# A change to a kernel

A Trainium2 kernel in raw Bass. Each change is traced through the code before it is run; then its result is given, and at the end why.

## The inputs

From the reference program:

~~~python
kernel_name = 'mk_metaformer_d2_conv_nhwc256_r4_540b03'
~~~

The reference program's inputs, by name, type and shape:

~~~text
x: float32 [8, 32, 32, 64]
L0_conv_gamma: float32 []
L0_ffn_gate_w: float32 [64, 16]
L0_ffn_gate_b: float32 [16]
L0_ffn_w1: float32 [16, 64, 128]
L0_ffn_w2: float32 [16, 64, 128]
L0_ffn_w3: float32 [16, 128, 64]
L1_conv_kernel: float32 [3, 3, 64, 64]
L1_ffn_W_gat: float32 [64, 16]
L1_ffn_att_src: float32 [4, 4]
L1_ffn_att_dst: float32 [4, 4]
L1_ffn_b_gat: float32 [16]
L1_ffn_ln_gamma: float32 [16]
L1_ffn_ln_beta: float32 [16]
L1_ffn_W1: float32 [4, 64, 128]
L1_ffn_b1: float32 [4, 128]
L1_ffn_W2: float32 [4, 128, 64]
L1_ffn_b2: float32 [4, 64]
L1_ffn_edge_index: int32 [2, 262144]
~~~

## The kernel

This version passes the check below. Parts that the changes do not touch are left out, as marked.

~~~python
from contextlib import ExitStack
import concourse.bass as bass
from concourse import mybir
F32 = mybir.dt.float32
BF16 = mybir.dt.bfloat16
I32 = mybir.dt.int32
U32 = mybir.dt.uint32
ALU = mybir.AluOpType
ACT = mybir.ActivationFunctionType
X = mybir.AxisListType.X
P = 128
B, HW_, C = 8, 1024, 64
N = B * HW_
T = N // P
E = 262144
EC = E // P
# ... lines 17 to 20 left out
ROW = 24
HEADS, NE = 4, 4
Q = HEADS * (NE + 1)
FAR = -3.0e38
NONE = -1.0e30
class Steps:
    def __init__(self, engine, sem):
        self.engine, self.sem, self.n = engine, sem, 0
    def mark(self, ins):
        ins.then_inc(self.sem, 1)
        self.n += 1
        return self.n
    def link(self, ins):
        self.mark(ins)
        self.engine.wait_ge(self.sem, self.n)
# ... lines 36 to 38 left out
    def sb(self, name, shape, dt=F32):
        return self.ctx.enter_context(self.nc.sbuf_tensor(f"{self.phase}_{name}", shape, dt))
    def ps(self, name, shape):
        return self.ctx.enter_context(self.nc.psum_tensor(f"{self.phase}_{name}", shape, F32))
    def sem(self, name):
        return self.nc.alloc_semaphore(f"{self.phase}_{name}")
def wait_apart(engine, sem, value, spare):
    register, met, least = spare
# ... lines 47 to 49 left out
def constants(nc, edge_index, ident, p_sign, keys, zeros):
    with ExitStack() as ctx:
        a = Arena(nc, ctx, "constants")
        part = a.sb("part", [P, 1], I32)
# ... lines 54 to 58 left out
        steps = a.sem("key_steps")
# ... lines 60 to 62 left out
        def _(pool):
# ... lines 64 to 67 left out
            st.link(pool.iota(part[:, :], pattern=[[0, 1]], base=0, channel_multiplier=1))
            st.link(pool.memset(zeros[:, :], 0.0))
        @block.vector
        def _(dve):
            dve.wait_ge(made, 3)
            st = Steps(dve, signs)
            st.link(dve.tensor_scalar(part[:, :], part[:, :], 1, None, ALU.bitwise_and))
            st.link(dve.tensor_copy(bit[:, :], part[:, :]))
            st.mark(dve.tensor_scalar(p_sign[:, 0:1], bit[:, :], -2.0, 1.0, ALU.mult, ALU.add))
            st.link(dve.tensor_scalar(p_sign[:, 1:2], bit[:, :], 2.0, -1.0, ALU.mult, ALU.add))
            st = Steps(dve, steps)
# ... lines 79 to 94 left out
class Sort:
    ROUND = 4 * P
    ROUNDS = EC // ROUND
    STAGES = range(12, 19)
    def __init__(self, a, keys, p_sign):
        self.keys, self.p_sign, self.cur = keys, p_sign, 0
        self.steps = a.sem("sort_steps")
# ... lines 102 to 106 left out
    def start(self, dve):
        self.st = Steps(dve, self.steps)
# ... lines 109 to 111 left out
    def wait_written(self, dve):
        if self.st.n:
            dve.wait_ge(self.steps, self.st.n)
# ... lines 115 to 121 left out
    def exchange_first(self, dve, half, j, to, last=False):
        st = self.st
# ... lines 124 to 150 left out
        to = 1 - self.cur
# ... lines 152 to 166 left out
        to = 1 - self.cur if n % 2 or m < n - 2 else (2 if m == n - 2 else 0)
# ... lines 168 to 173 left out
    def turn_round(self, pe, bank, ident, stage, back, r, spare):
        if r == 0:
            wait_apart(pe, self.wanted, stage * 2 + back + 1, spare)
        before = (stage * 2 + back) * self.ROUNDS + r
        wait_apart(pe, self.copied, before + 1, spare)
        for t in range(4):
            at = r * self.ROUND + t * P
            ins = pe.transpose(bank[:, t * P:(t + 1) * P], self.keys[0][:, at:at + P], ident[:, :])
# ... lines 182 to 185 left out
def gather(pool, to, rows, index, done, bound=None):
    where = bass.IndirectOffsetOnAxis(ap=index, axis=0)
    if bound is None:
        pool.indirect_dma_start(to, None, rows, where).then_inc(done, 16)
    else:
        pool.indirect_dma_start(to, None, rows, where, bounds_check=bound, oob_is_err=False).then_inc(done, 16)
class Search:
    L = 64
    def __init__(self, nc, a, name, base, before, keys_dram, pivots_dram, ends_dram, ends_f, starts_f,
                 less, found=None):
        L = self.L
        self.nc, self.base, self.before, self.ends_dram = nc, base, before, ends_dram
# ... lines 198 to 200 left out
        self.bound = a.sb(name + "_bound", [P, T], I32)
        self.tops = a.sb(name + "_tops", [P, L])
# ... lines 203 to 205 left out
        self.at = a.sb(name + "_at", [P, T])
# ... lines 207 to 209 left out
        self.steps = a.sem(name + "_steps")
# ... lines 211 to 215 left out
    def load_tops(self, sp):
        with self.nc.allow_non_contiguous_dma(reason="a value per row"):
            tops = self.tables[0].rearrange("(i c) -> c i", c=self.L)[self.L - 1, :]
            sp.dma_start(self.tops[:, :], tops.partition_broadcast(P)).then_inc(self.tops_in, 16)
    def number(self, pool):
        pool.iota(self.node[:, :], pattern=[[P, T]], base=self.base + 1, channel_multiplier=1).then_inc(self.made, 1)
    def gathers(self, pool, n):
        pool.wait_ge(self.level, n + 1)
        for t in range(T):
            gather(pool, self.found[:, t, :], self.tables[n].rearrange("(r c) -> r c", c=self.L),
                   self.index[n][:, t:t + 1], self.rows_in[n])
    def count(self, dve, n):
        L, less, counts, at = self.L, self.less, self.counts, self.at
        if n == 0:
            self.st = Steps(dve, self.steps)
        st = self.st
        if n == 0:
            dve.wait_ge(self.made, 1)
            st.link(dve.tensor_scalar(self.bound[:, :], self.node[:, :], SRC_BITS, KEY_ONE, ALU.logical_shift_left,
                                      ALU.bitwise_or))
            dve.wait_ge(self.tops_in, 16)
            values = self.tops[:, :].unsqueeze(1).to_broadcast([P, T, L])
# ... lines 238 to 240 left out
        st.link(dve.tensor_tensor(less[:, :, :], values, per_channel(self.bound[:, :].bitcast(F32), L), ALU.is_lt))
        st.link(dve.tensor_reduce(counts[n][:, :], less[:, :, :], X, ALU.add))
        if n == 0:
            st.link(dve.tensor_scalar(at[:, :], counts[0][:, :], L - 1.0, None, ALU.min))
        elif n == 1:
            st.link(dve.tensor_scalar(counts[1][:, :], counts[1][:, :], L - 1.0, None, ALU.min))
            st.link(dve.scalar_tensor_tensor(at[:, :], at[:, :], float(L), counts[1][:, :], ALU.mult, ALU.add))
        if n < 2:
            dve.tensor_copy(self.index[n][:, :], at[:, :]).then_inc(self.level, 1)
        else:
            dve.scalar_tensor_tensor(self.ends_f[:, :], at[:, :], float(L), counts[2][:, :], ALU.mult, ALU.add)\
# ... lines 252 to 261 left out
def per_channel(v, n):
    return v.unsqueeze(2).to_broadcast([v.shape[0], v.shape[1], n])
class Norm:
    def __init__(self, a, name, groups, width, eps):
        self.groups, self.width, self.eps = groups, width, eps
        self.squares = a.sb(name + "_squares", [P, groups, width])
        self.mean = a.sb(name + "_mean", [P, groups])
        self.var = a.sb(name + "_var", [P, groups])
        self.root = a.sb(name + "_root", [P, groups])
        self.rstd = a.sb(name + "_rstd", [P, groups])
        self.var_ready = a.sem(name + "_var_ready")
        self.root_ready = a.sem(name + "_root_ready")
    def vector(self, dve, st, y, x, nth, y_ready, meanwhile=None):
        w = self.width
        st.link(dve.tensor_reduce(self.mean[:, :], x, X, ALU.add))
        st.link(dve.tensor_scalar(self.mean[:, :], self.mean[:, :], -1.0 / w, None, ALU.mult))
        st.link(dve.tensor_tensor(y, x, per_channel(self.mean[:, :], w), ALU.add))
        st.link(dve.tensor_tensor(self.squares[:, :, :], y, y, ALU.mult))
        st.link(dve.tensor_reduce(self.var[:, :], self.squares[:, :, :], X, ALU.add))
        dve.tensor_scalar(self.var[:, :], self.var[:, :], 1.0 / w, self.eps, ALU.mult, ALU.add)\
            .then_inc(self.var_ready, 1)
        if meanwhile is not None:
            meanwhile()
        dve.wait_ge(self.root_ready, nth + 1)
        st.link(dve.reciprocal(self.rstd[:, :], self.root[:, :]))
        dve.tensor_tensor(y, y, per_channel(self.rstd[:, :], w), ALU.mult).then_inc(y_ready, 1)
        dve.wait_ge(y_ready, nth + 1)
    def scalar(self, act, nth):
        act.wait_ge(self.var_ready, nth + 1)
        act.activation(self.root[:, :], self.var[:, :], ACT.Sqrt).then_inc(self.root_ready, 1)
class LoopSteps:
    def __init__(self, engine, sem, i, per):
        self.engine, self.sem, self.i, self.per, self.n = engine, sem, i, per, 0
    def mark(self, ins):
        ins.then_inc(self.sem, 1)
        self.n += 1
    def link(self, ins):
        self.mark(ins)
        self.engine.wait_ge(self.sem, self.i * self.per + self.n)
    def link_apart(self, ins, spare):
        self.mark(ins)
        wait_apart(self.engine, self.sem, self.i * self.per + self.n, spare)
    def end(self):
        assert self.n == self.per, (self.n, self.per)
def top_two(dve, st, a, name, values, G, K):
    order = a.sb(name + "_order", [P, K])
    pick = a.sb(name + "_pick", [P, G, K])
    rest = a.sb(name + "_rest", [P, G, K])
    best = a.sb(name + "_best", [P, G])
    masks = [a.sb(name + f"_mask{n}", [P, G, K]) for n in range(2)]
    tops = [a.sb(name + f"_top{n}", [P, G]) for n in range(2)]
    rank = order[:, :].unsqueeze(1).to_broadcast([P, G, K])
    for k in range(K):
        st.mark(dve.memset(order[:, k:k + 1], float(K - k)))
    for n in range(2):
        now = values if n == 0 else rest[:, :, :]
        st.link(dve.tensor_reduce(tops[n][:, :], now, X, ALU.max))
        st.link(dve.tensor_tensor(pick[:, :, :], now, per_channel(tops[n][:, :], K), ALU.is_equal))
        st.link(dve.tensor_tensor(pick[:, :, :], pick[:, :, :], rank, ALU.mult))
        st.link(dve.tensor_reduce(best[:, :], pick[:, :, :], X, ALU.max))
        st.link(dve.tensor_tensor(masks[n][:, :, :], rank, per_channel(best[:, :], K), ALU.is_equal))
# ... lines 323 to 333 stand in the diff
    st.mark(dve.tensor_tensor(masks[0][:, :, :], masks[0][:, :, :], per_channel(w[0][:, :], K), ALU.mult))
    st.link(dve.tensor_tensor(masks[1][:, :, :], masks[1][:, :, :], per_channel(w[1][:, :], K), ALU.mult))
    st.link(dve.tensor_tensor(out, masks[0][:, :, :], masks[1][:, :, :], ALU.add))
TB = T // B
def split_rows(dve, st, y, rough, parts, ready):
    for n in (1, 0):
        st.link(dve.tensor_copy(rough[:, :, :], y[:, :, :]))
        st.mark(dve.tensor_copy(parts[:, :, n, :], rough[:, :, :]))
        st.link(dve.tensor_tensor(y[:, :, :], y[:, :, :], rough[:, :, :], ALU.subtract))
    dve.tensor_copy(parts[:, :, 2, :], y[:, :, :]).then_inc(ready, 1)
def split_weights(dve, st, w, remainder, same, cross):
    st.link(dve.tensor_copy(same[0], w))
    st.link(dve.tensor_copy(cross[C:2 * C], w[C:2 * C]))
    st.link(dve.tensor_tensor(remainder, w, same[0], ALU.subtract))
    st.link(dve.tensor_copy(same[1], remainder))
    st.link(dve.tensor_tensor(cross[0:C], remainder[0:C], same[1][0:C], ALU.subtract))
class SplitWeights:
    def __init__(self, a, w1, w2):
        self.sources = (w1, w2)
        self.K, self.H = w1.shape[0], w1.shape[2]
        width = self.K * self.H
        self.w = [a.sb(f"w{n}", [P, width]) for n in range(2)]
        self.left = a.sb("left", [P, width])
        self.ws = [[a.sb(f"w{m}_part{n}", [P, width], BF16) for n in range(3)] for m in range(2)]
        self.loaded = a.sem("weights_in")
        self.parted = a.sem("weights_split")
    def load(self, act):
        for n, source in enumerate(self.sources):
            for half in range(2):
# ... lines 363 to 366 left out
        st = Steps(pool, self.parted)
        for w, parts in zip(self.w, self.ws):
            split_weights(pool, st, w[:, :], self.left[:, :], [parts[0][:, :], parts[1][:, :]], parts[2][:, :])
def attention(nc, x, gamma, x_sb, stacks, ident, sort, weights):
    with ExitStack() as ctx:
        a = Arena(nc, ctx, "attention")
        y = a.sb("y", [P, TB, C])
        y1 = a.sb("y1", [P, TB, C])
        parts = a.sb("parts", [P, TB, 3, C])
        rough = a.sb("rough", [P, TB, C], BF16)
        aT = a.sb("aT", [C, TB * P])
        gam = a.sb("gam", [P, 1])
        top = a.sb("top", [C, 1])
        probs = a.sb("probs", [C, C])
        total = a.sb("total", [C, 1])
        part = a.sb("part", [C, 1])
        gram = a.ps("gram", [C, 512])
        mix = a.ps("mix", [P, TB * C])
        turned = a.ps("turned", [C, TB * P])
        turned1 = [a.ps(f"turned1_{n}", [P, TB * P]) for n in range(2)]
        n0 = Norm(a, "n0", TB, C, 1e-6)
        n1 = Norm(a, "n1", TB, C, 1e-5)
        x_in = a.sem("x_in")
        gam_in = a.sem("gam_in")
        steps = a.sem("dve_steps")
# ... lines 392 to 396 left out
        exp_ready = a.sem("exp_ready")
        probs_ready = a.sem("probs_ready")
        mix_ready = a.sem("mix_ready")
        normed = a.sem("normed")
# ... lines 401 to 405 left out
        def _(sp):
            with nc.allow_non_contiguous_dma(reason="256 B rows"):
                sp.dma_start(x_sb[:, :, :], x.rearrange("b (t r) w c -> (r w) (b t) c", t=TB)).then_inc(x_in, 16)
            sp.dma_start(gam[:, :], gamma.to_broadcast([P, 1])).then_inc(gam_in, 16)
# ... lines 410 to 414 left out
        def _(dve):
# ... lines 416 to 418 left out
            for b in range(B):
                st = LoopSteps(dve, steps, b, 21)
                xb = x_sb[:, b * TB:(b + 1) * TB, :]
# ... lines 422 to 425 left out
                dve.tensor_reduce(top[:, :], gram[:, 0:C], X, ALU.max, negate=True).then_inc(shift_ready, 1)
                sort.early(dve)
                dve.wait_ge(exp_ready, b + 1)
                st.link(dve.reciprocal(part[:, :], total[:, :]))
                dve.tensor_scalar(probs[:, :], probs[:, :], part[:, 0:1], None, ALU.mult).then_inc(probs_ready, 1)
                sort.early(dve)
                dve.wait_ge(mix_ready, b + 1)
                st.link(dve.scalar_tensor_tensor(xb, mix[:, :].rearrange("p (t c) -> p t c", t=TB), gam[:, 0:1],
                                                 xb, ALU.mult, ALU.add))
                n1.vector(dve, st, y1[:, :, :], xb, b, normed, lambda: sort.early(dve))
# ... lines 436 to 440 left out
        def _(act):
            with act.Fori(0, B) as b:
# ... lines 443 to 446 left out
                act.activation(probs[:, :], gram[:, 0:C], ACT.Exp, bias=top[:, 0:1], accum_out=total[:, :])\
                    .then_inc(exp_ready, 1)
                n1.scalar(act, b)
                for n in range(2):
                    act.wait_ge(y1_turned, 2 * b + n + 1)
                    act.activation(stacks[n][:, bass.ds(b * TB * P, TB * P)], turned1[n][:, :], ACT.Copy)\
                        .then_inc(y1_copied, 1)
        @block.tensor
        def _(pe):
            spare = pe.alloc_register(f"pe_spare_{a.phase}"), gam_in, 16
            with pe.Fori(0, B) as b:
                pe.wait_ge(y_ready, b + 1)
                for t in range(TB):
                    ins = pe.matmul(gram[:, 0:C], y[:, t, :], y[:, t, :], start=(t == 0), stop=(t == TB - 1))
                ins.then_inc(gram_ready, 1)
                for t in range(TB):
# ... lines 463 to 466 left out
                for t in range(TB):
# ... lines 468 to 471 left out
                for n in range(2):
                    for t in range(TB):
# ... lines 474 to 476 left out
def gates(nc, gate_w, gate_b, stacks, weightsT, ident, sort):
    K = gate_w.shape[1]
    with ExitStack() as ctx:
# ... lines 480 to 485 left out
        gap, gap_exp = a.sb("gap", [P, T]), a.sb("gap_exp", [P, T])
# ... lines 487 to 494 left out
        steps = a.sem("gate_steps")
        gap_ready = a.sem("gap_ready")
# ... lines 497 to 523 left out
        def _(dve):
# ... lines 525 to 527 left out
            st = Steps(dve, steps)
            sort.early(dve, 4)
            dve.wait_ge(logits_ready, 1)
            bias = gb[:, :].unsqueeze(1).to_broadcast([P, 32, K])
# ... lines 532 to 534 left out
            dve.wait_ge(steps, st.n)
            masks, tops = top_two(dve, st, a, "gate", logits[:, :, :], T, K)
            two_weights(dve, st, a, "gate", dispatch[:, :, :], tops, masks, gap, gap_exp, gap_ready, gap_exp_ready)
            for n in range(2):
                st.link(dve.tensor_copy(rough[:, :, :], dispatch[:, :, :]))
                st.mark(dve.tensor_copy(parts[:, :, n, :], rough[:, :, :]))
                st.link(dve.tensor_tensor(dispatch[:, :, :], dispatch[:, :, :], rough[:, :, :], ALU.subtract))
# ... lines 542 to 544 left out
        def _(act):
            act.wait_ge(gap_ready, 1)
            act.activation(gap_exp[:, :], gap[:, :], ACT.Exp).then_inc(gap_exp_ready, 1)
# ... lines 548 to 550 left out
def experts(nc, weights, w3, x_sb, stacks, weightsT, ident, sort, keys, pivots, zeros, cleared):
    K, H, ws = weights.K, weights.H, weights.ws
    G = 4 * P
# ... lines 554 to 558 left out
    with ExitStack() as ctx:
# ... lines 560 to 588 left out
        def _(pe):
# ... lines 590 to 605 left out
            def rounds(stage, e, half):
                for back_turn, at in enumerate(TURN_AT):
                    if stage is not None and at <= e < at + sort.ROUNDS // 2:
                        sort.turn_round(pe, back, ident, stage, back_turn, 2 * (e - at) + half, spare)
            def group(g, first, turns=0, stage=None):
                tokens = [s[:, bass.ds(g * G, G)] for s in stacks]
                for e in range(K):
                    n = g * K + e
                    wait_apart(pe, h1_read, n + 1, spare)
                    for part in range(3):
                        ins = pe.matmul(h1[:, e % 2, :], ws[0][part][:, e * H:(e + 1) * H], tokens[part // 2],
                                        start=(part == 0), stop=(part == 2))
# ... lines 618 to 624 left out
                    for part in range(3):
                        ins = pe.matmul(h2[:, e % 2, :], ws[1][part][:, e * H:(e + 1) * H], tokens[part // 2],
                                        start=(part == 0), stop=(part == 2))
# ... lines 628 to 642 left out
        def _(act):
# ... lines 644 to 648 left out
            def group(g, first, stage=None):
                for e in range(K):
# ... lines 651 to 654 left out
                    for back_turn, at in enumerate(TURN_AT):
# ... lines 656 to 667 left out
        def _(dve):
# ... lines 669 to 680 left out
            def add_back(g):
                wait_apart(dve, back_ready, g + 2, spare)
                tiles = x_sb[:, bass.ds(g * 4, 4), :]
# ... lines 684 to 704 left out
            def share(i, window, halves):
                first, steps = window
# ... lines 707 to 749 left out
class LastWeights:
    def __init__(self, a, W_gat, W1):
        self.W_gat, self.W1 = W_gat, W1
        self.K, self.H = W1.shape[0], W1.shape[2]
        F = HEADS * NE
# ... lines 755 to 768 left out
        st = Steps(dve, self.parted)
        for w, parts in ((self.wg, self.wgs), (self.u1, self.us)):
            split_weights(dve, st, w[:, :], self.left[:, 0:w.shape[1]], [parts[0][:, :], parts[1][:, :]], parts[2][:, :])
def convolve(nc, kernel_w, x_sb, stacks, ident, keys, pivots, ends_dram, kept, blocks_i, ends_f, starts_f,
# ... lines 773 to 775 left out
    with ExitStack() as ctx:
# ... lines 777 to 831 left out
        def _(dve):
# ... lines 833 to 870 left out
            dve.wait_ge(y_ready, B)
# ... lines 872 to 939 left out
def publish(nc, last_weights, find_last, att_src, att_dst, b1, W2, b2, stacks, eo, ident, rows, ad_sb, table, a_dst_dram,
            keys_dram, ends_f, starts_f, edge_ad_dram, blocks_i, chunk_f, first_dst):
    K, H, wgs, us = last_weights.K, last_weights.H, last_weights.wgs, last_weights.us
    F = HEADS * NE
    G = 4 * P
    GROUPS = N // G
    LAG = 2
    with ExitStack() as ctx:
# ... lines 948 to 959 left out
        to = a.sb("to", [P, T], U32)
        part = a.sb("part", [P, 1], I32)
# ... lines 962 to 976 left out
        steps = a.sem("spread_steps")
# ... lines 978 to 990 left out
        marks = {}
        block = ctx.enter_context(nc.Block())
        @block.vector
        def _(dve):
# ... lines 995 to 1034 left out
            def add_bias(g):
                wait_apart(dve, back_ready, g + 2, spare)
                dve.tensor_tensor(eo[:, bass.ds(g * 4, 4), :], back[:, :, :],
                                  ub2[:, :].unsqueeze(1).to_broadcast([P, 4, K * C]), ALU.add).then_inc(added, 1)
# ... lines 1039 to 1104 left out
        def _(pool):
            pool.iota(part[:, :], pattern=[[0, 1]], base=0, channel_multiplier=1).then_inc(made, 1)
            pool.wait_ge(steps, marks["chunk"])
            gather(pool, keys[:, :].bitcast(F32), keys_dram.rearrange("(r c) -> r c", c=BLK), chunk_i[:, :], keys_in)
            find_last.gathers(pool, 1)
            pool.wait_ge(node_steps, marks["rows"])
# ... lines 1111 to 1114 left out
            pool.wait_ge(steps, marks["cut"])
# ... lines 1116 to 1123 left out
        def _(sp):
# ... lines 1125 to 1130 left out
            sp.wait_ge(node_steps, marks["rows"])
            sp.dma_start(table.rearrange("(t p) k -> p t k", p=P), rows[:, :, :]).then_inc(stored, 16)
            sp.dma_start(a_dst_dram.rearrange("(t p) k -> p t k", p=P), ad_sb[:, :, :]).then_inc(stored, 16)
            sp.wait_ge(stored, 32)
            find_last.shift(sp)
def edge_loop(nc, keys_dram, table, edge_ad_dram, edge_rows_dram, blocks_i, chunk_f, last_dst, state):
    W = BLK // 2
    W1 = W + 1
    with ExitStack() as ctx:
# ... lines 1140 to 1155 left out
        rows = slots("rows", [P, W, ROW])
        ad = slots("ad", [P, W, HEADS])
        out = slots("out", [P, W, ROW])
# ... lines 1159 to 1162 left out
        tops = a.sb("tops", [P, HEADS, W1])
        before = a.sb("before", [P, HEADS, W])
        gaps = a.sb("gaps", [P, 2, HEADS, W])
# ... lines 1166 to 1174 left out
        summed = slot_sems("summed")
        copied = slot_sems("copied")
        stored = slot_sems("stored")
        steps = a.sem("edge_steps")
        first = a.sem("first_steps")
        gaps_ready = a.sem("gaps_ready")
# ... lines 1181 to 1184 left out
        out_rows = edge_rows_dram.rearrange("(r c) k -> r (c k)", c=W)
        LAST = E // W - 1
        def flat(v):
            return v[:, :, :].rearrange("p h w -> p (h w)")
        def wide(v):
            return v.unsqueeze(1).to_broadcast([P, HEADS, W])
        def prepare(dve, st, s):
# ... lines 1192 to 1198 left out
            st.link(dve.tensor_tensor(keep[s][:, :, 1:W1], wide(dst_f[s][:, 1:W1]), wide(dst_f[s][:, 0:W]),
                                      ALU.is_equal))
            st.link(dve.tensor_scalar(fresh[s][:, :, 1:W1], keep[s][:, :, 1:W1], 1.0, -FAR, ALU.subtract, ALU.mult))
        @block.gpsimd
        def _(pool):
# ... lines 1204 to 1207 left out
            for s in range(2):
                gather(pool, keys[s][:, :].bitcast(F32), key_rows, key_i[s][:, :], keys_in[s], bound=last)
            gather(pool, ad[0][:, :, :].rearrange("p c k -> p (c k)"), ad_rows, ad_i[0][:, :], ad_in[0], bound=last)
            spare = pool.alloc_register("pool_spare"), first, 22
            with pool.Fori(0, blocks) as i:
                for s in range(2):
# ... lines 1214 to 1216 left out
                    pool.wait_ge(summed[s], i)
                    gather(pool, keys[s][:, :].bitcast(F32), key_rows, key_i[s][:, :], keys_in[s], bound=last)
                    for c in range(W):
                        gather(pool, rows[s][:, c, :], table, src[s][:, c:c + 1].bitcast(U32), rows_in[s])
# ... lines 1221 to 1224 left out
                    wait_apart(pool, summed[o], i + s, spare)
                    gather(pool, ad[o][:, :, :].rearrange("p c k -> p (c k)"), ad_rows, ad_i[o][:, :], ad_in[o],
                           bound=last)
# ... lines 1228 to 1236 left out
        def _(dve):
# ... lines 1238 to 1250 left out
            st.link(dve.memset(dst_f[1][:, W:W1], float(2 * E)))
# ... lines 1252 to 1256 left out
            st.mark(dve.memset(tops[:, :, W:W1], NONE))
# ... lines 1258 to 1262 left out
            with dve.Fori(0, blocks) as i:
                st = LoopSteps(dve, steps, i, 42)
                for s in range(2):
# ... lines 1266 to 1271 left out
                    st.link(dve.tensor_tensor(raw[:, :, :], rows[s][:, :, Q:ROW].rearrange("p w h -> p h w"),
                                              held[:, :, 1:W1], ALU.add))
                    st.mark(dve.tensor_copy(score[:, :, 0:1], tops[:, :, W:W1]))
# ... lines 1275 to 1277 left out
                    st.link(dve.tensor_tensor_scan(flat(tops), flat(fresh[s]), flat(score), 0.0, ALU.add, ALU.max))
                    st.mark(dve.tensor_tensor(gaps[:, 1, :, :], score[:, :, 1:W1], tops[:, :, 1:W1], ALU.subtract))
                    st.link(dve.tensor_tensor(before[:, :, :], tops[:, :, 0:W], fresh[s][:, :, 1:W1], ALU.add))
                    dve.tensor_tensor(gaps[:, 0, :, :], before[:, :, :], tops[:, :, 1:W1], ALU.subtract)\
                        .then_inc(gaps_ready, 1)
# ... lines 1283 to 1290 left out
                    st.link(dve.tensor_tensor(per_head, rows[s][:, :, 0:Q].rearrange("p w (h k) -> p h k w", h=HEADS),
                                              weight[:, :, :].unsqueeze(2).to_broadcast([P, HEADS, NE + 1, W]),
                                              ALU.mult))
                    dve.tensor_tensor_scan(flat(sums), flat(decay), flat(terms), 0.0, ALU.mult, ALU.add)\
                        .then_inc(summed[s], 1)
# ... lines 1296 to 1298 left out
            dve.wait_ge(summed[1], blocks)
            dve.tensor_copy(state[:, 0:Q], sums[:, :, W]).then_inc(first, 1)
            dve.tensor_copy(state[:, Q:ROW], tops[:, :, W]).then_inc(first, 1)
        @block.scalar
        def _(act):
            blocks = act.value_load(blocks_i[0:1, 0:1], min_val=1, max_val=EC // BLK)
            with act.Fori(0, blocks) as i:
                for s in range(2):
                    act.wait_ge(gaps_ready, i * 2 + s + 1)
                    act.activation(weight[:, :, :], gaps[:, 1, :, :], ACT.Exp)
                    act.activation(decay[:, :, 1:W1].rearrange("p (h k) w -> p h k w", h=HEADS),
                                   gaps[:, 0, :, :].unsqueeze(2).to_broadcast([P, HEADS, NE + 1, W]), ACT.Exp)\
                        .then_inc(weights_ready, 1)
                    act.wait_ge(summed[s], i + 1)
                    act.activation(out[s][:, :, 0:Q], sums[:, :, 1:W1].rearrange("p q w -> p w q"), ACT.Copy)
                    act.activation(out[s][:, :, Q:ROW], tops[:, :, 1:W1].rearrange("p h w -> p w h"), ACT.Copy)\
                        .then_inc(copied[s], 1)
def join_chunks(nc, ends_dram, edge_rows_dram, ident, chunk_f, blocks_i, first_dst, last_dst, state):
    W1 = P + 1
    with ExitStack() as ctx:
# ... lines 1319 to 1325 left out
        tops = a.sb("tops", [Q, P])
        gaps = a.sb("gaps", [Q, 2, P])
# ... lines 1328 to 1339 left out
        old = a.sb("old", [P, ROW])
        new = a.sb("new", [P, ROW])
        gap2 = a.sb("gap2", [P, 2, HEADS])
# ... lines 1343 to 1346 left out
        steps = a.sem("join_steps")
        cols_turned = a.sem("cols_turned")
        gaps_ready = a.sem("gaps_ready")
        exps_ready = a.sem("exps_ready")
# ... lines 1351 to 1353 left out
        gap2_ready = a.sem("gap2_ready")
        exp2_ready = a.sem("exp2_ready")
        fixed = a.sem("rows_fixed")
        marks = {}
        block = ctx.enter_context(nc.Block())
        @block.vector
        def _(dve):
            st = Steps(dve, steps)
            per_head = cols[:, 1, :].rearrange("p (h k) -> p h k", h=HEADS)
            st.mark(dve.tensor_copy(cols[:, 0, :], state[:, 0:Q]))
            st.mark(dve.tensor_copy(per_head, per_channel(state[:, Q:ROW], NE + 1)))
            st.mark(dve.tensor_copy(cols[:, 2, :], last_dst[:, :].to_broadcast([P, Q])))
            st.link(dve.tensor_copy(cols[:, 3, :], first_dst[:, :].to_broadcast([P, Q])))
            marks["cols"] = st.n
            st.link(dve.tensor_scalar(node_f[:, :], first_dst[:, :], 1.0, float(N), ALU.add, ALU.min))
            st.link(dve.tensor_copy(node_i[:, :], node_f[:, :]))
            marks["node"] = st.n
# ... lines 1371 to 1377 left out
            st.link(dve.tensor_scalar(end_f[:, :], end_f[:, :], 1.0, None, ALU.subtract))
            st.link(dve.scalar_tensor_tensor(end_f[:, :], beyond[:, :], float(2 * E), end_f[:, :], ALU.mult, ALU.add))
            st.link(dve.tensor_copy(last_i[:, :], end_f[:, :]))
            marks["last"] = st.n
# ... lines 1382 to 1387 left out
            st.link(dve.tensor_scalar(pens[:, :], same[:, :], 1.0, -FAR, ALU.subtract, ALU.mult))
            st.link(dve.tensor_tensor_scan(tops[:, :], pens[:, :], row[:, 1, :], 0.0, ALU.add, ALU.max))
            st.mark(dve.tensor_tensor(gaps[:, 1, :], row[:, 1, :], tops[:, :], ALU.subtract))
            st.mark(dve.memset(gaps[:, 0, 0:1], FAR))
            st.link(dve.tensor_tensor(gaps[:, 0, 1:P], tops[:, 0:P - 1], pens[:, 1:P], ALU.add))
            dve.tensor_tensor(gaps[:, 0, 1:P], gaps[:, 0, 1:P], tops[:, 1:P], ALU.subtract).then_inc(gaps_ready, 1)
            dve.wait_ge(exps_ready, 1)
# ... lines 1395 to 1398 left out
            st.link(dve.tensor_tensor(carry[:, 1, 1:P], tops[:, 0:P - 1], joined[:, 1:P], ALU.mult))
            st.link(dve.tensor_scalar(none[:, :], joined[:, :], 1.0, -NONE, ALU.subtract, ALU.mult))
            st.link(dve.tensor_tensor(carry[:, 1, :], carry[:, 1, :], none[:, :], ALU.add))
            marks["carry"] = st.n
# ... lines 1403 to 1405 left out
            carried = back[:, 1, 0:Q:NE + 1]
            st.link(dve.tensor_tensor(new[:, Q:ROW], old[:, Q:ROW], carried, ALU.max))
            st.mark(dve.tensor_tensor(gap2[:, 0, :], old[:, Q:ROW], new[:, Q:ROW], ALU.subtract))
            dve.tensor_tensor(gap2[:, 1, :], carried, new[:, Q:ROW], ALU.subtract).then_inc(gap2_ready, 1)
            dve.wait_ge(steps, st.n)
            dve.wait_ge(exp2_ready, 1)
            for n, sums_n in enumerate((old[:, 0:Q], back[:, 0, :])):
                st.link(dve.tensor_tensor(part2[:, n, :].rearrange("p (h k) -> p h k", h=HEADS),
                                          sums_n.rearrange("p (h k) -> p h k", h=HEADS),
                                          per_channel(exp2[:, n, :], NE + 1), ALU.mult))
            st.link(dve.tensor_tensor(new[:, 0:Q], part2[:, 0, :], part2[:, 1, :], ALU.add))
            marks["new"] = st.n
        @block.tensor
        def _(pe):
            pe.wait_ge(steps, marks["cols"])
            for n in range(4):
                ins = pe.transpose(turned[:, n * P:(n + 1) * P], cols[:, n, :], ident[:, :])
            ins.then_inc(cols_turned, 1)
            pe.wait_ge(steps, marks["carry"])
            for n in range(2):
                ins = pe.transpose(returned[:, n * Q:(n + 1) * Q], carry[:, n, :], ident[0:Q, 0:Q])
            ins.then_inc(carry_turned, 1)
        @block.scalar
        def _(act):
            act.wait_ge(gaps_ready, 1)
            act.wait_ge(steps, marks["last"])
            act.activation(exps[:, :, :], gaps[:, :, :], ACT.Exp).then_inc(exps_ready, 1)
            act.wait_ge(gap2_ready, 1)
            act.activation(exp2[:, :, :], gap2[:, :, :], ACT.Exp).then_inc(exp2_ready, 1)
        @block.gpsimd
        def _(pool):
            pool.wait_ge(steps, marks["node"])
            gather(pool, end_f[:, :], ends_dram.rearrange("(n a) -> n a", a=1), node_i[:, :], end_in)
            pool.wait_ge(steps, marks["last"])
            gather(pool, old[:, :], edge_rows_dram, last_i[:, :], old_in, bound=E - 1)
            pool.wait_ge(steps, marks["new"])
            pool.indirect_dma_start(edge_rows_dram, bass.IndirectOffsetOnAxis(ap=last_i[:, :], axis=0), new[:, :], None,
                                    bounds_check=E - 1, oob_is_err=False).then_inc(fixed, 16)
            pool.wait_ge(fixed, 16)
# ... lines 1445 to 1450 stand in the diff
        empty = a.sb("empty", [P, T])
# ... lines 1452 to 1476 stand in the diff
        edge_in = a.sem("edge_in")
        gaps_ready = a.sem("gaps_ready")
        exps_ready = a.sem("exps_ready")
        normed = a.sem("normed")
        gap2_ready = a.sem("gap2_ready")
# ... lines 1482 to 1488 stand in the diff
            st = Steps(dve, steps)
            st.mark(dve.memset(edge[:, :, 0:Q], 0.0))
            st.mark(dve.memset(edge[:, :, Q:ROW], NONE))
            st.mark(dve.tensor_tensor(empty[:, :], starts_f[:, :], ends_f[:, :], ALU.is_equal))
            st.link(dve.tensor_scalar(at_f[:, :], ends_f[:, :], 1.0, None, ALU.subtract))
            st.link(dve.scalar_tensor_tensor(at_f[:, :], empty[:, :], float(2 * E), at_f[:, :], ALU.mult, ALU.add))
# ... lines 1495 to 1560 stand in the diff
            for t in range(T):
                gather(pool, edge[:, t, :], edge_rows_dram, at[:, t:t + 1], edge_in, bound=E - 1)
        @block.sync
        def _(sp):
            sp.dma_start(last_row[:, :], table[N - 1, :].partition_broadcast(P)).then_inc(last_in, 16)
            for n, v in enumerate((b_gat, ln_gamma, ln_beta)):
                sp.dma_start(vec[:, n, :], v.partition_broadcast(P)).then_inc(vec_in, 16)
            for b in range(B):
                sp.wait_ge(result, b + 1)
                sp.dma_start(out_dram[b, :, :, :].rearrange("(t r) w c -> (r w) t c", t=TB), x_sb[:, b * TB:(b + 1) * TB, :])\
                    .then_inc(stored, 16)
            sp.wait_ge(stored, 16 * B)
def build(nc, x, gamma, gate_w, gate_b, w1, w2, w3, kernel_w, W_gat, att_src, att_dst, b_gat, ln_gamma, ln_beta,
          W1, b1, W2, b2, edge_index, out):
    keys_dram = nc.dram_tensor("keys_dram", (E,), F32).ap()
    pivots_dram = nc.dram_tensor("pivots_dram", (E // BLK,), F32).ap()
    ends_dram = nc.dram_tensor("ends_dram", (N + 1,), F32).ap()
    last_src_dram = nc.dram_tensor("last_src_dram", (N + 1,), F32).ap()
    table = nc.dram_tensor("table", (N, ROW), F32).ap()
    a_dst_dram = nc.dram_tensor("a_dst_dram", (N, HEADS), F32).ap()
    edge_ad_dram = nc.dram_tensor("edge_ad_dram", (E, HEADS), F32).ap()
    edge_rows_dram = nc.dram_tensor("edge_rows_dram", (E, ROW), F32).ap()
    with ExitStack() as ctx:
        a = Arena(nc, ctx, "all")
        ident = a.sb("ident", [P, P])
        p_sign = a.sb("p_sign", [P, 2])
        x_sb = a.sb("x_sb", [P, T, C])
        blocks_i = a.sb("blocks_i", [P, 1], I32)
        chunk_f = a.sb("chunk_f", [P, 1])
        first_dst = a.sb("first_dst", [P, 1])
        last_dst = a.sb("last_dst", [P, 1])
        state = a.sb("state", [P, ROW])
        ends_f = a.sb("ends_f", [P, T])
        starts_f = a.sb("starts_f", [P, T])
        kept = a.sb("kept", [P, 1])
        last_ends, last_starts = a.sb("last_ends", [P, T]), a.sb("last_starts", [P, T])
        ad_sb = a.sb("ad_sb", [P, T, HEADS])
        rows = a.sb("rows", [P, T, ROW])
        stacks = [a.sb(f"stack{n}", [P, N], BF16) for n in range(2)]
        with ExitStack() as sorting:
# ... lines 1601 to 1606 left out
            with ExitStack() as inner:
                weightsT = Arena(nc, inner, "inner").sb("weightsT", [3 * w1.shape[0], N], BF16)
                attention(nc, x, gamma, x_sb, stacks, ident, sort, weights)
                gates(nc, gate_w, gate_b, stacks, weightsT, ident, sort)
                experts(nc, weights, w3, x_sb, stacks, weightsT, ident, sort, keys_dram, pivots_dram, zeros,
                        [v.rearrange("n k -> (n k)") for v in (edge_ad_dram, edge_rows_dram)])
        eo = a.sb("eo", [P, T, NE * C])
        with ExitStack() as inner:
# ... lines 1615 to 1618 left out
            convolve(nc, kernel_w, x_sb, stacks, ident, keys_dram, pivots_dram, ends_dram, kept, blocks_i, ends_f, starts_f,
                     find_last, last_weights, eo[:, :, 0:Search.L])
            publish(nc, last_weights, find_last, att_src, att_dst, b1, W2, b2, stacks, eo, ident, rows, ad_sb, table,
                    a_dst_dram, keys_dram, ends_f, starts_f, edge_ad_dram, blocks_i, chunk_f, first_dst)
        edge_loop(nc, keys_dram, table, edge_ad_dram, edge_rows_dram, blocks_i, chunk_f, last_dst, state)
        join_chunks(nc, ends_dram, edge_rows_dram, ident, chunk_f, blocks_i, first_dst, last_dst, state)
        route(nc, b_gat, ln_gamma, ln_beta, edge_rows_dram, table, ends_f, starts_f, last_ends, last_starts, rows, ad_sb,
              x_sb, eo, out)
# ... lines 1627 to 1629 left out
_OUTS = [((B, 32, 32, C), "float32")]
def kernel(**inputs):
# ... lines 1632 to 1637 left out
    for name in _INS:
        a = _np.ascontiguousarray(inputs[name])
        arrays[f"in_{name}_dram"] = a
        args.append(nc.dram_tensor(f"in_{name}_dram", a.shape, _mybir.dt.from_np(a.dtype), kind="ExternalInput").ap())
    for i, (shape, dtype) in enumerate(_OUTS):
        dt = _mybir.dt.from_np(_np.dtype(dtype))
        args.append(nc.dram_tensor(f"out_{i}_dram", shape, dt, kind="ExternalOutput").ap())
# ... lines 1645 to 1648 left out
~~~

## The check

Each version is built for the chip and then run in the instruction-level simulator with its race detector on. The run must end, and the outputs must be finite and agree with the reference within bounds. A version can fail by a data race, a semaphore race, a deadlock, NaN or inf, wrong values, a read of memory that it has not written, or a refusal by the build. The simulator fills memory that was never written with NaN and refuses most reads of bytes that still belong to an earlier tile. The race detector takes semaphore waits and drains, with what follows from them, as order. Queue order serves between TensorE's matmuls and transposes, except in the row-tile case below; on another engine it does not order a compute instruction's write after an earlier compute instruction's read, whatever the distance. It also counts as data races, when nothing orders them, two engines on one PSUM bank and 32-partition quadrant, reads included; two matmuls from different row tiles of one tiling mode into one bank and quadrant; and two Pool instructions in which different Q7 cores both read or both write the same 16 partitions, the cores being counted from each operand's start partition. A wait on an engine's compute instruction covers its earlier compute instructions. Most reads of SBUF or PSUM bytes last written under another tensor's name are refused, padding included.

## Change 1, to the kernel above

~~~diff
--- before.py
+++ after.py
@@ -323,11 +323,11 @@
         if n == 0:
             st.link(dve.scalar_tensor_tensor(rest[:, :, :], masks[0][:, :, :], FAR, values, ALU.mult, ALU.add))
     return masks, tops
-def two_weights(dve, st, a, name, out, tops, masks, gap, gap_exp, gap_ready, exp_ready):
+def two_weights(dve, st, a, name, out, tops, masks, gap, gap_exp, gap_ready, exp_ready, nth=0):
     G, K = out.shape[1], out.shape[2]
     w = [a.sb(name + f"_w{n}", [P, G]) for n in range(2)]
     dve.tensor_tensor(gap[:, :], tops[1][:, :], tops[0][:, :], ALU.subtract).then_inc(gap_ready, 1)
-    dve.wait_ge(exp_ready, 1)
+    dve.wait_ge(exp_ready, nth + 1)
     st.link(dve.tensor_scalar(w[1][:, :], gap_exp[:, :], 1.0, None, ALU.add))
     st.link(dve.reciprocal(w[0][:, :], w[1][:, :]))
     st.link(dve.tensor_tensor(w[1][:, :], w[0][:, :], gap_exp[:, :], ALU.mult))
@@ -1445,6 +1445,8 @@
 def route(nc, b_gat, ln_gamma, ln_beta, edge_rows_dram, table, ends_f, starts_f, last_ends, last_starts, rows,
           ad_sb, x_sb, eo, out_dram):
     F = HEADS * NE
+    PARTS = 4
+    TP = T // PARTS
     with ExitStack() as ctx:
         a = Arena(nc, ctx, "route")
         edge = a.sb("edge", [P, T, ROW])
@@ -1452,25 +1454,25 @@
         at_f = a.sb("at_f", [P, T])
         at = a.sb("at", [P, T], U32)
         vec = a.sb("vec", [P, 3, F])
-        mine = a.sb("mine", [P, T, HEADS])
-        top = a.sb("top", [P, T, HEADS])
+        mine = a.sb("mine", [P, TP, HEADS])
+        top = a.sb("top", [P, TP, HEADS])
         last_row = a.sb("last_row", [P, ROW])
         times = a.sb("times", [P, T])
         absent = a.sb("absent", [P, T])
-        shared = a.sb("shared", [P, T, HEADS])
-        gap = a.sb("gap", [P, 3, T, HEADS])
-        e2 = a.sb("e2", [P, 3, T, HEADS])
-        part = a.sb("part", [P, T, Q])
-        part3 = a.sb("part3", [P, T, Q])
-        total = a.sb("total", [P, T, Q])
-        inverse = a.sb("inverse", [P, T, HEADS])
-        agg = a.sb("agg", [P, T, F])
-        scores = a.sb("scores", [P, T, NE])
-        gate = a.sb("gate", [P, T, NE])
-        gap2, gap2_exp = a.sb("gap2", [P, T]), a.sb("gap2_exp", [P, T])
+        shared = a.sb("shared", [P, TP, HEADS])
+        gap = a.sb("gap", [P, 3, TP, HEADS])
+        e2 = a.sb("e2", [P, 3, TP, HEADS])
+        part = a.sb("part", [P, TP, Q])
+        part3 = a.sb("part3", [P, TP, Q])
+        total = a.sb("total", [P, TP, Q])
+        inverse = a.sb("inverse", [P, TP, HEADS])
+        agg = a.sb("agg", [P, TP, F])
+        scores = a.sb("scores", [P, TP, NE])
+        gate = a.sb("gate", [P, TP, NE])
+        gap2, gap2_exp = a.sb("gap2", [P, TP]), a.sb("gap2_exp", [P, TP])
         weighted = a.sb("weighted", [P, TB, NE * C])
         summed = a.sb("summed", [P, TB, C])
-        norm = Norm(a, "norm", T, F, 1e-5)
+        norm = Norm(a, "norm", TP, F, 1e-5)
         vec_in = a.sem("vec_in")
         last_in = a.sem("last_in")
         steps = a.sem("route_steps")
@@ -1482,7 +1484,7 @@
         gap2_exp_ready = a.sem("gap2_exp_ready")
         result = a.sem("result_ready")
         stored = a.sem("result_stored")
-        marks = {}
+        marks, gaps_marks = {}, []
         block = ctx.enter_context(nc.Block())
         @block.vector
         def _(dve):
@@ -1495,66 +1497,69 @@
             st.link(dve.tensor_scalar(at_f[:, :], at_f[:, :], 0.0, None, ALU.max))
             st.link(dve.tensor_copy(at[:, :], at_f[:, :]))
             marks["at"] = st.n
-            st.link(dve.tensor_tensor(mine[:, :, :], rows[:, :, Q:ROW], ad_sb[:, :, :], ALU.add))
-            st.link(dve.scalar_tensor_tensor(mine[:, :, :], mine[:, :, :], 0.2, mine[:, :, :], ALU.mult, ALU.max))
             dve.wait_ge(last_in, 16)
+            dve.wait_ge(vec_in, 48)
             st.link(dve.tensor_tensor(times[:, :], last_ends[:, :], last_starts[:, :], ALU.subtract))
-            st.mark(dve.tensor_scalar(absent[:, :], times[:, :], 0.0, NONE, ALU.is_le, ALU.mult))
-            st.link(dve.tensor_tensor(shared[:, :, :], last_row[:, Q:ROW].unsqueeze(1).to_broadcast([P, T, HEADS]),
-                                      ad_sb[:, :, :], ALU.add))
-            st.link(dve.scalar_tensor_tensor(shared[:, :, :], shared[:, :, :], 0.2, shared[:, :, :], ALU.mult, ALU.max))
-            st.link(dve.tensor_tensor(shared[:, :, :], shared[:, :, :], per_channel(absent[:, :], HEADS), ALU.add))
-            st.link(dve.tensor_tensor(top[:, :, :], mine[:, :, :], shared[:, :, :], ALU.max))
-            dve.wait_ge(edge_in, 16 * T)
-            st.link(dve.tensor_tensor(top[:, :, :], top[:, :, :], edge[:, :, Q:ROW], ALU.max))
-            st.mark(dve.tensor_tensor(gap[:, 2, :, :], shared[:, :, :], top[:, :, :], ALU.subtract))
-            st.mark(dve.tensor_tensor(gap[:, 0, :, :], edge[:, :, Q:ROW], top[:, :, :], ALU.subtract))
-            marks["gaps"] = st.n
-            dve.tensor_tensor(gap[:, 1, :, :], mine[:, :, :], top[:, :, :], ALU.subtract).then_inc(gaps_ready, 1)
-            dve.wait_ge(exps_ready, 1)
-            def by_head(v):
-                return v.rearrange("p t (h k) -> p t h k", h=HEADS)
-            def wide(v):
-                return v.unsqueeze(3).to_broadcast([P, T, HEADS, NE + 1])
-            st.mark(dve.tensor_tensor(by_head(total[:, :, :]), by_head(edge[:, :, 0:Q]), wide(e2[:, 0, :, :]), ALU.mult))
-            st.mark(dve.tensor_tensor(by_head(part[:, :, :]), by_head(rows[:, :, 0:Q]), wide(e2[:, 1, :, :]), ALU.mult))
-            st.link(dve.tensor_tensor(e2[:, 2, :, :], e2[:, 2, :, :], per_channel(times[:, :], HEADS), ALU.mult))
-            st.mark(dve.tensor_tensor(by_head(part3[:, :, :]), by_head(last_row[:, 0:Q].unsqueeze(1).to_broadcast([P, T, Q])),
-                                      wide(e2[:, 2, :, :]), ALU.mult))
-            st.link(dve.tensor_tensor(total[:, :, :], total[:, :, :], part[:, :, :], ALU.add))
-            st.link(dve.tensor_tensor(total[:, :, :], total[:, :, :], part3[:, :, :], ALU.add))
-            st.link(dve.tensor_scalar(inverse[:, :, :], by_head(total[:, :, :])[:, :, :, 0], 1e-16, None, ALU.add))
-            st.link(dve.reciprocal(inverse[:, :, :], inverse[:, :, :]))
-            st.link(dve.tensor_tensor(by_head(agg[:, :, :]), by_head(total[:, :, :])[:, :, :, 1:NE + 1],
-                                      inverse[:, :, :].unsqueeze(3).to_broadcast([P, T, HEADS, NE]), ALU.mult))
-            dve.wait_ge(vec_in, 48)
-            def vector(n):
-                return vec[:, n, :].unsqueeze(1).to_broadcast([P, T, F])
-            st.link(dve.tensor_tensor(agg[:, :, :], agg[:, :, :], vector(0), ALU.add))
-            norm.vector(dve, st, agg[:, :, :], agg[:, :, :], 0, normed)
-            st.link(dve.tensor_tensor(agg[:, :, :], agg[:, :, :], vector(1), ALU.mult))
-            st.link(dve.tensor_tensor(agg[:, :, :], agg[:, :, :], vector(2), ALU.add))
-            st.link(dve.tensor_reduce(scores[:, :, :], agg[:, :, :].rearrange("p t (h k) -> p t k h", h=HEADS), X, ALU.add))
-            st.link(dve.tensor_scalar(scores[:, :, :], scores[:, :, :], 1.0 / HEADS, None, ALU.mult))
-            masks, tops = top_two(dve, st, a, "best", scores[:, :, :], T, NE)
-            two_weights(dve, st, a, "best", gate[:, :, :], tops, masks, gap2, gap2_exp, gap2_ready, gap2_exp_ready)
-            for b in range(B):
-                tiles = slice(b * TB, (b + 1) * TB)
-                st.link(dve.tensor_tensor(weighted[:, :, :].rearrange("p t (e c) -> p t e c", e=NE),
-                                          eo[:, tiles, :].rearrange("p t (e c) -> p t e c", e=NE),
-                                          gate[:, tiles, :].unsqueeze(3).to_broadcast([P, TB, NE, C]), ALU.mult))
-                st.link(dve.tensor_reduce(summed[:, :, :], weighted[:, :, :].rearrange("p t (e c) -> p t c e", e=NE),
-                                          X, ALU.add))
-                dve.tensor_tensor(x_sb[:, tiles, :], x_sb[:, tiles, :], summed[:, :, :], ALU.add).then_inc(result, 1)
-                dve.wait_ge(result, b + 1)
+            st.link(dve.tensor_scalar(absent[:, :], times[:, :], 0.0, NONE, ALU.is_le, ALU.mult))
+            for n in range(PARTS):
+                now = slice(n * TP, (n + 1) * TP)
+                st.link(dve.tensor_tensor(mine[:, :, :], rows[:, now, Q:ROW], ad_sb[:, now, :], ALU.add))
+                st.link(dve.scalar_tensor_tensor(mine[:, :, :], mine[:, :, :], 0.2, mine[:, :, :], ALU.mult, ALU.max))
+                st.link(dve.tensor_tensor(shared[:, :, :], last_row[:, Q:ROW].unsqueeze(1).to_broadcast([P, TP, HEADS]),
+                                          ad_sb[:, now, :], ALU.add))
+                st.link(dve.scalar_tensor_tensor(shared[:, :, :], shared[:, :, :], 0.2, shared[:, :, :], ALU.mult, ALU.max))
+                st.link(dve.tensor_tensor(shared[:, :, :], shared[:, :, :], per_channel(absent[:, now], HEADS), ALU.add))
+                st.link(dve.tensor_tensor(top[:, :, :], mine[:, :, :], shared[:, :, :], ALU.max))
+                dve.wait_ge(edge_in, 16 * TP * (n + 1))
+                st.link(dve.tensor_tensor(top[:, :, :], top[:, :, :], edge[:, now, Q:ROW], ALU.max))
+                st.mark(dve.tensor_tensor(gap[:, 2, :, :], shared[:, :, :], top[:, :, :], ALU.subtract))
+                st.mark(dve.tensor_tensor(gap[:, 0, :, :], edge[:, now, Q:ROW], top[:, :, :], ALU.subtract))
+                gaps_marks.append(st.n)
+                dve.tensor_tensor(gap[:, 1, :, :], mine[:, :, :], top[:, :, :], ALU.subtract).then_inc(gaps_ready, 1)
+                dve.wait_ge(exps_ready, n + 1)
+                def by_head(v):
+                    return v.rearrange("p t (h k) -> p t h k", h=HEADS)
+                def wide(v):
+                    return v.unsqueeze(3).to_broadcast([P, TP, HEADS, NE + 1])
+                st.mark(dve.tensor_tensor(by_head(total[:, :, :]), by_head(edge[:, now, 0:Q]), wide(e2[:, 0, :, :]), ALU.mult))
+                st.mark(dve.tensor_tensor(by_head(part[:, :, :]), by_head(rows[:, now, 0:Q]), wide(e2[:, 1, :, :]), ALU.mult))
+                st.link(dve.tensor_tensor(e2[:, 2, :, :], e2[:, 2, :, :], per_channel(times[:, now], HEADS), ALU.mult))
+                st.mark(dve.tensor_tensor(by_head(part3[:, :, :]), by_head(last_row[:, 0:Q].unsqueeze(1).to_broadcast([P, TP, Q])),
+                                          wide(e2[:, 2, :, :]), ALU.mult))
+                st.link(dve.tensor_tensor(total[:, :, :], total[:, :, :], part[:, :, :], ALU.add))
+                st.link(dve.tensor_tensor(total[:, :, :], total[:, :, :], part3[:, :, :], ALU.add))
+                st.link(dve.tensor_scalar(inverse[:, :, :], by_head(total[:, :, :])[:, :, :, 0], 1e-16, None, ALU.add))
+                st.link(dve.reciprocal(inverse[:, :, :], inverse[:, :, :]))
+                st.link(dve.tensor_tensor(by_head(agg[:, :, :]), by_head(total[:, :, :])[:, :, :, 1:NE + 1],
+                                          inverse[:, :, :].unsqueeze(3).to_broadcast([P, TP, HEADS, NE]), ALU.mult))
+                def vector(m):
+                    return vec[:, m, :].unsqueeze(1).to_broadcast([P, TP, F])
+                st.link(dve.tensor_tensor(agg[:, :, :], agg[:, :, :], vector(0), ALU.add))
+                norm.vector(dve, st, agg[:, :, :], agg[:, :, :], n, normed)
+                st.link(dve.tensor_tensor(agg[:, :, :], agg[:, :, :], vector(1), ALU.mult))
+                st.link(dve.tensor_tensor(agg[:, :, :], agg[:, :, :], vector(2), ALU.add))
+                st.link(dve.tensor_reduce(scores[:, :, :], agg[:, :, :].rearrange("p t (h k) -> p t k h", h=HEADS), X, ALU.add))
+                st.link(dve.tensor_scalar(scores[:, :, :], scores[:, :, :], 1.0 / HEADS, None, ALU.mult))
+                masks, tops = top_two(dve, st, a, f"best{n}", scores[:, :, :], TP, NE)
+                two_weights(dve, st, a, f"best{n}", gate[:, :, :], tops, masks, gap2, gap2_exp, gap2_ready, gap2_exp_ready, n)
+                for b in range(n * B // PARTS, (n + 1) * B // PARTS):
+                    tiles = slice(b * TB, (b + 1) * TB)
+                    st.link(dve.tensor_tensor(weighted[:, :, :].rearrange("p t (e c) -> p t e c", e=NE),
+                                              eo[:, tiles, :].rearrange("p t (e c) -> p t e c", e=NE),
+                                              gate[:, b * TB - n * TP:(b + 1) * TB - n * TP, :].unsqueeze(3).to_broadcast([P, TB, NE, C]), ALU.mult))
+                    st.link(dve.tensor_reduce(summed[:, :, :], weighted[:, :, :].rearrange("p t (e c) -> p t c e", e=NE),
+                                              X, ALU.add))
+                    dve.tensor_tensor(x_sb[:, tiles, :], x_sb[:, tiles, :], summed[:, :, :], ALU.add).then_inc(result, 1)
+                    dve.wait_ge(result, b + 1)
         @block.scalar
         def _(act):
-            act.wait_ge(gaps_ready, 1)
-            act.wait_ge(steps, marks["gaps"])
-            act.activation(e2[:, :, :, :], gap[:, :, :, :], ACT.Exp).then_inc(exps_ready, 1)
-            norm.scalar(act, 0)
-            act.wait_ge(gap2_ready, 1)
-            act.activation(gap2_exp[:, :], gap2[:, :], ACT.Exp).then_inc(gap2_exp_ready, 1)
+            for n in range(PARTS):
+                act.wait_ge(gaps_ready, n + 1)
+                act.wait_ge(steps, gaps_marks[n])
+                act.activation(e2[:, :, :, :], gap[:, :, :, :], ACT.Exp).then_inc(exps_ready, 1)
+                norm.scalar(act, n)
+                act.wait_ge(gap2_ready, n + 1)
+                act.activation(gap2_exp[:, :], gap2[:, :], ACT.Exp).then_inc(gap2_exp_ready, 1)
         @block.gpsimd
         def _(pool):
             pool.wait_ge(steps, marks["at"])
~~~

### Trace

1. The hunks, in order.
   - `two_weights` gains `nth=0`, and its wait becomes `wait_ge(exp_ready, nth + 1)`.
   - `route` gains `PARTS = 4` and `TP = T // PARTS`. With N = 8192, T = 64 and TP = 16.
   - The scratch tiles `mine`, `top`, `shared`, `gap`, `e2`, `part`, `part3`, `total`, `inverse`, `agg`, `scores`, `gate`, `gap2` and `gap2_exp`, and the `Norm` tiles, shrink from T to TP columns.
   - `gaps_marks` is added as a list.
   - The DVE body becomes a loop of four parts. It waits on `edge_in`, `exps_ready`, `root_ready`, `normed` and `gap2_exp_ready` with growing values, and `vec_in` is waited for earlier.
   - The ACT body becomes a loop of four parts.
   - The Pool gathers and the SP stores are unchanged.

2. `two_weights`. The `gates` call passes no `nth`, so it still waits for 1. The `route` calls pass n = 0..3 and wait for 1, 2, 3, 4. ACT gives one `gap2_exp_ready` increment per part, each after `gap2_ready >= n + 1`. The only incrementer is ACT's own in-order stream, so each value names one instruction. The counts agree.

3. Shapes and space. `edge[:, now, Q:ROW]` is [P, 16, 4] against `top` [P, 16, 4]. `gate` has 16 columns and is read at `b * TB - n * TP`, with TB = 8. For n = 0, b = 0, 1 this gives 0:8 and 8:16. For n = 1, b = 2, 3 it gives 16-16 = 0 and 24-16 = 8. For n = 3, b = 6, 7 it gives 48-48 = 0 and 8. The range `n * B // PARTS` gives pairs 0-1, 2-3, 4-5, 6-7. All slices lie inside `gate`. `top_two` is called with names `best0`..`best3`, so four sets of quarter-size tiles replace one full set, apart from three extra [P, 4] `order` tiles; every name is distinct. Space falls overall.

4. Reuse of single scratch tiles across parts: can part 1 overwrite something part 0 still reads?
   - `gap`: ACT reads it in the Exp that increments `exps_ready`. DVE waits for `exps_ready >= n + 1` before going on, so part n+1's writes come after.
   - `mine`, `top` and `shared` feed the three gap subtractions. The last increments `gaps_ready`, ACT waits on that and on `gaps_marks[n]`, and DVE waits for ACT.
   - `e2`: ACT writes part 1 after `gaps_ready >= 2`. DVE issues that instruction only after part 0's links, and the `total` additions that are linked after the `part3` mark wait for its count.
   - `var` and `root`: ACT reads `var` before `root_ready`, which DVE awaits. The `reciprocal` that reads `root` is linked.
   - `gap2_exp`: its last DVE read is the linked `w[0] * gap_exp` multiply. `gap2` is read by ACT before `gap2_exp_ready`.
   - `agg` and `gate` are read by linked instructions, and `summed` is covered by `wait_ge(result, b + 1)`.

   No unordered reuse appears.

5. Removed and moved waits. `wait_ge(vec_in, 48)` moved up. SP issues the `last_row` load and three `vec` loads with no wait in front, so 48 means all three, and the move creates no cycle. `last_in` is one load of 16. The `absent` instruction is now a link and so is ordered before `shared`. `marks["at"]` is still taken before the loop, so Pool is released as before.

6. Could ACT and DVE lock up? At n = 0, DVE posts `gaps_ready` 1 and ACT answers `exps_ready` 1. DVE posts `var_ready` 1 and ACT answers `root_ready` 1. DVE posts `gap2_ready` 1 and ACT answers 1. Part 1 repeats the pattern with 2, and part 3 with 4. `gaps_marks[n]` is the value of `st.n` before the last gap subtraction, so DVE does reach it. The chain always moves.

7. The edge wait. Pool runs `for t in range(T): gather(pool, edge[:, t, :], edge_rows_dram, at[:, t:t + 1], edge_in, bound=E - 1)`. That is 64 gathers, issued after one wait on `marks["at"]`, and each does `.then_inc(done, 16)` on the one semaphore `edge_in`. The removed line was `wait_ge(edge_in, 16 * T)` = 1024, the sum of every increment, which only the completion of all 64 can meet. The new line is `dve.wait_ge(edge_in, 16 * TP * (n + 1))`: 256, 512, 768, 1024.

8. Does 256 mean that gathers 0..15 have landed? Pool has no wait between gather 15 and gather 16, so gathers 16..63 can be in flight when DVE stands at 256. The Trainium skill's page on DMA (bandwidth and descriptors) says that a DMA runs on up to 16 engines that finish independently, each posting its own +1, and that when DMAs in flight share a semaphore, a wait for 16·(k+1) can pass before DMA k has fully landed, because a later one's completions fill the count. For example, if fifteen engines have posted for gathers 0..16 (15 × 17 = 255) and one of them posts for gather 17, the count is 256 while the sixteenth engine still owes all its bytes. Nothing on the page makes completions FIFO across those engines.

9. Is there another line that orders the gathers with the wait? DVE's part 0 reads `edge[:, 0:16, Q:ROW]` right after the 256 wait, with no other wait on Pool or on a per-part semaphore. `edge_in` is a single `a.sem("edge_in")`, not a set of four. Issue from the same Pool queue gives start order, not order of completion; that page also states that two DMAs through the same engine are not ordered in their writes. So the suspicion stands: 256, 512 and 768 can each be met by different sets of increments. Only the final 1024 is exact.

10. What follows from it. The read of `edge` in parts 0..2 is then also unordered with the gathers' writes, which makes a data race on the same bytes possible. If such a read came early, it would see the memset values 0.0 and NONE, which are finite, so NaN is not the natural sign. The immediate defect is the ambiguous wait at 256, present on every schedule because the 64 gathers are issued without a pause.

11. The remaining place: SP's stores. SP waits for `result >= b + 1`, and DVE increments `result` in order with a wait after each. Stores read `x_sb` tiles that DVE does not write again, and SP's final wait is on the full sum, `16 * B`.

12. Weighing. Shapes, slices, counts and scratch reuse all close. The one fault is the set of partial waits on `edge_in`, shared by 64 gathers in flight. It is met first at the 256 wait, before any value could be wrong, and it is structural rather than a matter of timing. The forecast is that the check reports a semaphore race, with the unordered reads of `edge` as its consequence.

Verdict before the run: it fails with a semaphore race (chance of passing: 7 in 100).

### Result

The version failed with a semaphore race.

~~~text
SemaphoreRace: DVE (I-8209) waits for semaphore $241 route_edge_in >= 256, which can be met by Pool (I-8675) (incremented it to 16), Pool (I-8678) (incremented it to 32), Pool (I-8681) (incremented it to 48), Pool (I-8684) (incremented it to 64), Pool (I-8687) (incremented it to 80), Pool (I-8690) (incremented it to 96), Pool (I-8693) (incremented it to 112), Pool (I-8696) (incremented it to 128), Pool (I-8699) (incremented it to 144), Pool (I-8702) (incremented it to 160), Pool (I-8705) (incremented it to 176), Pool (I-8708) (incremented it to 192), Pool (I-8711) (incremented it to 208), Pool (I-8714) (incremented it to 224), Pool (I-8717) (incremented it to 240), Pool (I-8720) (incremented it to 256) and also by Pool (I-8717) (incremented it to 240), Pool (I-8720) (incremented it to 256), Pool (I-8723) (incremented it to 272), Pool (I-8726) (incremented it to 288), Pool (I-8729) (incre
~~~

## Trying a fix

Step 8 found this: DVE's I-8209 is part 0's wait for 256, Pool's I-8675 to I-8720 are gathers 0..15, and I-8723 (272) starts part 1; the message is cut. Pool must confirm each part before issuing the next, which needs no more semaphores than $241.

~~~diff
--- before.py
+++ after.py
@@ -1565,4 +1565,6 @@
             pool.wait_ge(steps, marks["at"])
             for t in range(T):
+                if t and t % TP == 0:
+                    pool.wait_ge(edge_in, 16 * t)
                 gather(pool, edge[:, t, :], edge_rows_dram, at[:, t:t + 1], edge_in, bound=E - 1)
         @block.sync
~~~

Pool's waits at t = 16, 32 and 48 ask for 256, 512 and 768, exactly what the gathers issued so far give. Every later increment is then ordered after those DVE counts, so each wait names one set and covers its reads of edge. Pool waits only for its own transfers, so no cycle arises, and no semaphore or space is added. The remaining risk is a fault in later parts that this one hid. Chance of passing: 91 in 100.

The patched version passed the check.

The pass confirms that no counted set is ambiguous once Pool pauses at t = 16, 32 and 48; the patched version was not run on a chip. The patch cures the fault but adds more order than needed: gathers of neighbouring parts no longer overlap, though DVE's work on a part still can overlap later gathers. "Pool must confirm each part" is too strong: one semaphore per part, awaited at its full 256, would also name one set.

## Why change 1 failed

The deciding rule is in the Trainium skill's DMA page: engines of one DMA finish independently, and DMAs in flight on one semaphore can fill one another's count. Before the change `16 * T` = 1024 was the sum of all increments, which no subset could meet. By that page a chip could be harmed too: DVE could read `edge[:, now, Q:ROW]` before a gather's bytes land, finding the memset's NONE (not run).

The trace in hindsight. Steps 7 to 9 decided it, and they hold; step 8's example recounts correctly. The result settles the doubt at 256; the waits for 512 and 768 follow the same arithmetic, though the printed message names only 256. The early read of `edge` in step 10 is possible by the same rule; the printed message does not show it. The patched version keeps one semaphore and its growing totals: a partial total is sound when later increments are ordered after those it counts. It also keeps the scratch reuse and ACT handshakes of steps 4 and 6, which supports their closing in the simulator.

To carry over. When one wait for the full total of a DMA semaphore is split into waits for partial totals, check whether later DMAs on that semaphore can already be in flight; if so, either give each part a semaphore whose full total is awaited, or hold back the later DMAs until the earlier part's total is reached.
